# A change to a kernel

A Trainium2 kernel in raw Bass. Each change is traced through the code before it is run; then its result is given, and at the end why.

## The inputs

From the reference program:

~~~python
kernel_name = 'mk_audio_tower_d1_tok_aud1d512_r4_7c423b'
~~~

The reference program's inputs, by name, type and shape:

~~~text
x: float32 [64, 20000]
L0_attn_W_slow: float32 [2576, 128]
L0_attn_W_out: float32 [128, 512]
L0_attn_ln_gamma: float32 [128]
L0_attn_ln_beta: float32 [128]
L0_ffn_gate_w: float32 [8, 128]
L0_ffn_gate_b: float32 [8]
L0_ffn_sw1: float32 [2, 512, 128]
L0_ffn_sb1: float32 [2, 512]
L0_ffn_sw2: float32 [2, 128, 512]
L0_ffn_sb2: float32 [2, 128]
L0_ffn_rw1: float32 [8, 512, 128]
L0_ffn_rb1: float32 [8, 512]
L0_ffn_rw2: float32 [8, 128, 512]
L0_ffn_rb2: float32 [8, 128]
~~~

## The kernel

This version passes the check below. Parts that the changes do not touch are left out, as marked.

~~~python
from contextlib import ExitStack
import concourse.bass as bass
import numpy as np
from concourse import mybir
F32 = mybir.dt.float32
ALU = mybir.AluOpType
ACT = mybir.ActivationFunctionType
AX_X = mybir.AxisListType.X
P = 128
S, NF = 64, 158
LEN = 20000
HOP = 128
IN = 128
H, D = 8, 64
HD = H * D
NE, NSH, F = 8, 2, 512
EXPERTS = NE + NSH
FC = F // P
TILES = 80
REAL_TILES = NF // 2
# ... lines 21 to 32 stand in the diff
        def ps(name, shape):
            return ctx.enter_context(nc.psum_tensor(name, shape, F32))
        def sem(name):
            return ctx.enter_context(nc.semaphore(name))
        wslow = sb("wslow", [P, PROJ])
        mdct = sb("mdct", [P, 2, IN])
        gamma = sb("gamma", [P, 1])
        beta = sb("beta", [P, 1])
        masks = sb("masks", [P, 3, P])
        ident, mask_strict, mask_causal = masks[:, 0, :], masks[:, 1, :], masks[:, 2, :]
        minus_half = sb("minus_half", [P, 1])
        frames = sb("frames", [P, 3 * S])
        stats = sb("stats", [P, 2, 6])
        meanvar = sb("meanvar", [P, 2, 2])
        vareps = sb("vareps", [P, 2])
        rstd = sb("rstd", [P, 2])
# ... lines 49 to 54 left out
        rate = sb("rate", [P, 2 * H])
        rowmax = sb("rowmax", [P, 3, H])
        rowsum = sb("rowsum", [P, 3, H])
        rowinv = sb("rowinv", [P, 3, H])
        expd = sb("expd", [P, 3, HD])
        soft = sb("soft", [P, 3, HD])
        values = sb("values", [P, 2, HD])
        kqT = sb("kqT", [P, H // 2, 2, P])
        rkT = sb("rkT", [P, H // 2, P])
        PX = [sb(f"PX{u}", [P, 4, 192]) for u in range(UNITS)]
        Q = [sb(f"Q{u}", [P, 4, P]) for u in range(UNITS)]
# ... lines 66 to 71 stand in the diff
        held = sem("held")
        consts_in = sem("consts_in")
        half_set = sem("half_set")
        frames_in = sem("frames_in")
        ab_full = sem("ab_full")
        stats_ok = sem("stats_ok")
        meanvar_ok = sem("meanvar_ok")
        vareps_ok = sem("vareps_ok")
        rstd_ok = sem("rstd_ok")
# ... lines 81 to 86 left out
        rate_ok = sem("rate_ok")
        rowmax_ok = sem("rowmax_ok")
        shifted_ok = sem("shifted_ok")
        exp_ok = sem("exp_ok")
        rowsum_ok = sem("rowsum_ok")
        rowinv_ok = sem("rowinv_ok")
        soft_ok = sem("soft_ok")
        values_ok = sem("values_ok")
        turned_ok = sem("turned_ok")
        pxp_full = sem("pxp_full")
        power0_ok = sem("power0_ok")
        x0_ok = sem("x0_ok")
# ... lines 99 to 103 left out
        w_ok = sem("w_ok")
        z_ok = sem("z_ok")
        res_out = sem("res_out")
# ... lines 107 to 123 stand in the diff
            def load_frames(j):
                if not (isinstance(j, int) and j == 0):
                    sp.wait_ge(ab_full, 11 * (j - 1) + 1)
                    sp.sem_inc(held, 1)
                sp.dma_start(frames[:], frames_d[:, bass.ds(j * 2 * S, 3 * S)]).then_inc(frames_in, 16)
            def per_chain(dram, j, w):
                return dram.rearrange("(j w) h t d -> w j t h d", w=2)[w, bass.ds(j, 1), :, :, :]\
                    .rearrange("j t h d -> (j t) h d")
            def store_rk(j):
                sp.wait_ge(soft_ok, 3 * j + 3)
                sp.sem_inc(held, 1)
                for w in range(2):
                    sp.dma_start(per_chain(rk_d, j, w), soft[w * S:(w + 1) * S, 2, :]
                                 .rearrange("p (h d) -> p h d", h=H)).then_inc(rk_out, 16)
            def store_res(j):
                sp.wait_ge(res_ok, j + 1)
                sp.sem_inc(held, 1)
                sp.dma_start(res_d[bass.ds(j * P, P), :], res[:]).then_inc(res_out, 16)
            def prologue():
                for t, d in ((mdct[:], mdct_d), (masks[:], masks_d), (gamma[:], gamma_d), (beta[:], beta_d),
                             (wslow[:], wslow_d)):
                    sp.dma_start(t, d).then_inc(consts_in, 16)
                load_frames(0)
                store_res(0)
# ... lines 148 to 154 stand in the diff
                    store_rk(rest)
                if ln is not None:
                    store_res(ln)
                sp.wait_ge(w_ok, 12 * i + 12)
                sp.sem_inc(held, 1)
                for w in range(2):
                    sp.dma_start(per_chain(u_d, i, w), W[w * S:(w + 1) * S, 2:4, :, :]
                                 .rearrange("p u h d -> p (u h) d")).then_inc(u_out, 16)
                sp.wait_ge(z_ok, 2 * i + 2)
                sp.sem_inc(held, 1)
# ... lines 165 to 175 stand in the diff
                c = COL[name]
                n = 2 * H if name == "b" else HD
                pe.matmul(ab[slot][:, 0:n], normedT[:], wslow[:, c:c + n], start=True, stop=True)\
                    .then_inc(ab_full, 1)
            def frame_products(j):
                pe.wait_ge(frames_in, 16 * (j + 1))
                if not (isinstance(j, int) and j == 0):
                    pe.wait_ge(turned_ok, 3 * j)
                pe.matmul(ab[0][:, 0:IN], frames[:, 0:P], mdct[:, 0, :], start=True, stop=False)
                pe.matmul(ab[0][:, 0:IN], frames[:, S:S + P], mdct[:, 1, :], start=False, stop=True)\
                    .then_inc(ab_full, 1)
# ... lines 187 to 268 left out
            def horner(i, k, u):
# ... lines 270 to 278 left out
                for n in range(4):
                    rhs = PX[u][:, n, P:192] if k == 0 else W[:, u, n, :]
                    last = pe.matmul(tbp[u % 2][:, n * D:(n + 1) * D], Q[u][:, n, :], rhs, start=True, stop=True)
                last.then_inc(tbp_full, 1)
            def read_out(i):
                for u in range(2):
                    pe.wait_ge(w_ok, 12 * i + 11 + u)
                    for n in range(4):
                        last = pe.matmul(tbp[u][:, n * D:(n + 1) * D], AT[:, 4 * u + n, :], W[:, u, n, :],
                                         start=True, stop=True)
                    last.then_inc(tbp_full, 1)
            def round_(i, level):
                product(i, level, 0)
                product(i, level, 1)
                turn_power(i, level, 0)
                product(i, level, 2)
                turn_power(i, level, 1)
                product(i, level, 3)
                turn_power(i, level, 2)
                turn_power(i, level, 3)
            def prologue():
# ... lines 300 to 303 left out
                project_rk_v(0)
                project_rv(0)
                turn_keys(0)
# ... lines 307 to 313 stand in the diff
                    project_bkq(rest)
                round_(i, 0)
                if rest is not None:
                    project_rk_v(rest)
                round_(i, 1)
                if rest is not None:
                    project_rv(rest)
                round_(i, 2)
                if rest is not None:
                    turn_keys(rest)
                for u in range(UNITS):
                    product(i, 3, u)
                if ln is not None:
                    frame_products(ln)
                for u in range(UNITS):
                    horner(i, 0, u)
                for u in range(UNITS):
                    horner(i, 1, u)
                if ln is not None:
                    turn_normed(ln)
                for u in range(UNITS):
                    horner(i, 2, u)
# ... lines 336 to 342 stand in the diff
                dve.bn_stats(stats[:, n, :], src).then_inc(stats_ok, 1)
                dve.wait_ge(stats_ok, 2 * j + n + 1)
                dve.sem_inc(held, 1)
                dve.bn_aggr(meanvar[:, n, :], stats[:, n, :]).then_inc(meanvar_ok, 1)
                dve.wait_ge(meanvar_ok, 2 * j + n + 1)
                dve.tensor_scalar(vareps[:, n:n + 1], meanvar[:, n, 1:2], EPS, None, ALU.add).then_inc(vareps_ok, 1)
            def norm1_stats(j):
                dve.wait_ge(ab_full, 11 * j + 1)
                norm_stats(j, 0, ab[0][:, 0:IN])
            def norm1(j):
                dve.wait_ge(rstd_ok, 2 * j + 1)
# ... lines 354 to 364 left out
            def rates(j):
                dve.wait_ge(bexp_ok, j + 1)
                dve.tensor_scalar(bexp1[:], bexp[:], 1.0, None, ALU.add).then_inc(bexp1_ok, 1)
                dve.wait_ge(bexp1_ok, j + 1)
                dve.reciprocal(rate[:], bexp1[:]).then_inc(rate_ok, 1)
            def shift(j, n, slot, use):
                src = ab[slot][:, 0:HD].rearrange("p (h d) -> p h d", h=H)
                dve.wait_ge(ab_full, 11 * j + use)
                dve.tensor_reduce(rowmax[:, n, :], src, AX_X, ALU.max).then_inc(rowmax_ok, 1)
                dve.wait_ge(rowmax_ok, 3 * j + n + 1)
                if not (isinstance(j, int) and j == 0):
                    dve.wait_ge(soft_ok, 3 * (j - 1) + n + 1)
# ... lines 377 to 412 stand in the diff
                dve.tensor_tensor(x, head_cols(u % 2, 192)[:, :, :, P:192], x, ALU.add).then_inc(added_ok, 1)
            def copy_q(i, level, u):
                dve.wait_ge(tbp_full, 30 * i + 4 * (level + 1) + u + 1)
                dve.tensor_copy(Q[u][:].rearrange("p n c -> p (n c)"), tbp[u % 2][:]).then_inc(qdve_ok, 1)
            def add_w(i, k, u):
                dve.wait_ge(tbp_full, 30 * i + 16 + 4 * k + u + 1)
                if k == 0 and u == 2 and not (isinstance(i, int) and i == 0):
# ... lines 420 to 432 stand in the diff
                norm1_stats(0)
                norm1(0)
                norm2(0)
                rates(0)
# ... lines 437 to 482 stand in the diff
                act.wait_ge(ab_full, 11 * j + 2)
                act.activation(normedT[:], ab[1][:, 0:P], ACT.Identity, bias=beta[:], scale=gamma[:])\
                    .then_inc(normedT_ok, 1)
            def exp_rates(j):
                act.wait_ge(ab_full, 11 * j + 3)
                act.activation(bexp[:], ab[0][:, 0:2 * H], ACT.Exp, scale=-1.0).then_inc(bexp_ok, 1)
            def exp_rows(j, n):
                act.wait_ge(shifted_ok, 3 * j + n + 1)
                act.activation(expd[:, n, :], expd[:, n, :], ACT.Exp).then_inc(exp_ok, 1)
            def copy_turned(j):
                for n in range(3):
                    act.wait_ge(ab_full, 11 * j + 9 + n)
                    dst = kqT[:, :, n, :] if n < 2 else rkT[:]
                    act.copy(dst, ab[n % 2][:].rearrange("p (c t) -> p c t", c=H // 2)).then_inc(turned_ok, 1)
            def copy_power(i, level, u):
                act.wait_ge(added_ok, 16 * i + 4 * level + u + 1)
                dst = PX[u][:, :, 0:P] if level < 3 else Q[u][:]
                act.copy(heads(dst), head_cols(u % 2, 192)[:, :, :, 0:P]).then_inc(power_ok, 1)
            def copy_q(i, level, u):
                act.wait_ge(tbp_full, 30 * i + 4 * (level + 1) + u + 1)
                act.copy(Q[u][:].rearrange("p n c -> p (n c)"), tbp[u % 2][:]).then_inc(qact_ok, 1)
            def copy_z(i):
                if not (isinstance(i, int) and i == 0):
                    act.wait_ge(z_out, 32 * i)
# ... lines 507 to 517 stand in the diff
                exp_rates(0)
                for n in range(3):
# ... lines 520 to 562 stand in the diff
                    pool.wait_ge(w_ok, 12 * j)
                pool.sem_inc(held, 1)
                for u in range(UNITS):
# ... lines 566 to 737 stand in the diff
            return ctx.enter_context(nc.sbuf_tensor(name, shape, F32))
        def ps(name, shape):
            return ctx.enter_context(nc.psum_tensor(name, shape, F32))
        def sem(name):
            return ctx.enter_context(nc.semaphore(name))
        T = BATCH * P
        N = TILES // BATCH
# ... lines 745 to 752 left out
        minus_half = sb("minus_half3", [P, BATCH])
# ... lines 754 to 759 left out
        vareps = sb("vareps3", [P, BATCH])
        rstd = sb("rstd3", [P, BATCH])
# ... lines 762 to 783 left out
        held = sem("held3")
# ... lines 785 to 794 left out
        vareps_ok = sem("vareps_ok3")
        rstd_ok = sem("rstd_ok3")
# ... lines 797 to 813 left out
        def schedule(eng, body):
            body(0)
            with eng.Fori(1, N - 1) as i:
                body(i)
            body(N - 1)
        block = ctx.enter_context(nc.Block())
# ... lines 820 to 933 left out
        def _(act):
            def body(i):
                for k in range(BATCH):
                    act.wait_ge(hsp_full, BATCH * i + k + 1)
                    if k >= 2:
                        act.wait_ge(op_full, BATCH * i + k - 1)
                    act.copy(hsT[:, k % 2, :, :].rearrange("p c t -> p (c t)"), tp[k % 2][:]).then_inc(hsT_ok, 1)
                act.wait_ge(x2p_full, i + 1)
                act.copy(x2T[:], tp[0][:]).then_inc(x2T_ok, 1)
                act.wait_ge(router, ROUTER * i + 3)
                act.activation(lexp[:].rearrange("p k e -> p (k e)"), logit[:].rearrange("p k e -> p (k e)"),
                               ACT.Exp).then_inc(lexp_ok, 1)
                for e in range(EXPERTS):
                    for f in range(FC):
                        n = e * FC + f
                        act.wait_ge(up_full, EXPERTS * FC * i + n + 1)
                        if f == 0 and e >= 2:
                            act.wait_ge(dn_full, EXPERTS * i + e - 1)
                        act.activation(hid[e % 2][:, f, :], up[n % 3][:], ACT.Gelu, bias=b1[:, n:n + 1])\
                            .then_inc(hid_ok, 1)
            act.wait_ge(weights_in, 16 * len(weights))
            schedule(act, body)
        @block.gpsimd
        def _(pool):
            def body(i):
                pool.wait_ge(vareps_ok, i + 1)
                pool.tensor_tensor(rstd[:], vareps[:], minus_half[:], ALU.pow).then_inc(rstd_ok, 1)
            pool.wait_ge(consts_ok, 2)
            schedule(pool, body)
        @block.vector
        def _(dve):
# ... lines 965 to 998 left out
            def route(i):
# ... lines 1000 to 1016 left out
                for k in range(BATCH):
                    last = dve.max(top[:, k, :], prob[:, k, :])
# ... lines 1019 to 1043 left out
            dve.memset(minus_half[:], -0.5).then_inc(consts_ok, 1)
# ... lines 1045 to 1047 left out
            schedule(dve, body)
def audio_tower(nc, frames, mdct, wslow, gamma, beta, masks, wout, gatew, gateb, w1, b1, w2, b2, ident, out):
    chain_shape = [FRAMES, H, S, D]
    res_d = nc.dram_tensor("res_scratch", [TILES * P, IN], F32, kind="Internal").ap()
    rk_d = nc.dram_tensor("rk_scratch", chain_shape, F32, kind="Internal").ap()
# ... lines 1053 to 1060 stand in the diff
    half = length // 2
    f32 = np.float32
    n = np.arange(length, dtype=f32) + f32(0.5)
    k = f32(np.pi / half) * n[:half]
# ... lines 1065 to 1076 left out
def kernel(x, L0_attn_W_slow, L0_attn_W_out, L0_attn_ln_gamma, L0_attn_ln_beta, L0_ffn_gate_w, L0_ffn_gate_b,
# ... lines 1078 to 1085 left out
    frames = xp.reshape(S, blocks, HOP).transpose(2, 1, 0).reshape(HOP, blocks * S)
    mdct = mdct_matrix().reshape(2, HOP, IN).transpose(1, 0, 2)
    ws = arr(L0_attn_W_slow).reshape(H, 5 * D + 2, IN)
    part = [ws[:, n * D:(n + 1) * D].reshape(HD, IN) for n in (1, 0, 3, 2, 4)]
    wslow = np.concatenate(part + [ws[:, 5 * D], ws[:, 5 * D + 1]], 0).T
# ... lines 1091 to 1112 left out
~~~

## The check

Each version is built for the chip and then run in the instruction-level simulator with its race detector on. The run must end, and the outputs must be finite and agree with the reference within bounds. A version can fail by a data race, a semaphore race, a deadlock, NaN or inf, wrong values, a read of memory that it has not written, or a refusal by the build. The simulator fills memory that was never written with NaN and refuses most reads of bytes that still belong to an earlier tile.

## Change 1, to the kernel above

~~~diff
--- before.py
+++ after.py
@@ -21,12 +21,14 @@
 FRAMES = 2 * TILES
 UNITS = 4
 GROUP = 16
-PAIRS = FRAMES // GROUP // 2
+GROUPS = FRAMES // GROUP
+GT = GROUP // 2
+TS = S // GT
 BATCH = 4
 EPS = 1e-5
 COL = {"k": 0, "q": HD, "rk": 2 * HD, "v": 3 * HD, "rv": 4 * HD, "b": 5 * HD}
 PROJ = 5 * HD + 2 * H
-def delta_rule_tiles(nc, frames_d, mdct_d, wslow_d, gamma_d, beta_d, masks_d, res_d, rk_d, u_d, z_d):
+def tiles_and_recurrence(nc, frames_d, mdct_d, wslow_d, gamma_d, beta_d, masks_d, res_d, rk_d, u_d, z_d, h_d):
     with ExitStack() as ctx:
         def sb(name, shape):
             return ctx.enter_context(nc.sbuf_tensor(name, shape, F32))
@@ -66,6 +68,17 @@
         W = sb("W", [P, UNITS, 4, D])
         AT = sb("AT", [P, H, P])
         zrow = sb("zrow", [P, HD])
+        K = sb("K", [P, S, D])
+        U = sb("U", [P, S, D])
+        Z = sb("Z", [P, S, D])
+        prod = sb("prod", [P, S, D])
+        expo = sb("expo", [P, D])
+        shifted = sb("shifted", [P, D])
+        scores = sb("scores", [P, S])
+        read = sb("read", [P, D])
+        hmax = sb("hmax", [P, 1])
+        esum = sb("esum", [P, 1])
+        einv = sb("einv", [P, 1])
         ab = [ps(f"ab{n}", [P, 512]) for n in range(2)]
         pxp = [ps(f"pxp{n}", [P, 2, 512]) for n in range(2)]
         tbp = [ps(f"tbp{n}", [P, 512]) for n in range(2)]
@@ -107,17 +120,45 @@
         rk_out = sem("rk_out")
         u_out = sem("u_out")
         z_out = sem("z_out")
+        loaded = [sem(f"loaded{c}") for c in range(2)]
+        h_out = sem("h_out")
+        start_ok = sem("start_ok")
+        kprod_pool = sem("kprod_pool")
+        uprod_pool = sem("uprod_pool")
+        kprod_ok = sem("kprod_ok")
+        score_ok = sem("score_ok")
+        uprod_ok = sem("uprod_ok")
+        read_ok = sem("read_ok")
+        h_ok = sem("h_ok")
+        hmax_ok = sem("hmax_ok")
+        hshift_ok = sem("hshift_ok")
+        hexp_ok = sem("hexp_ok")
+        einv_ok = sem("einv_ok")
+        def pool_rows(t):
+            return 0 if t < 8 else (t + 1) // 2
+        POOL_FIRST = 8
+        POOL_STEPS = S - POOL_FIRST
         def head_cols(slot, width):
             return pxp[slot][:, :, 0:2 * width].rearrange("p b (j c) -> p b j c", j=2)
         def heads(t):
             return t.rearrange("p (b j) c -> p b j c", b=2)
-        def schedule(eng, prologue, body):
+        def schedule(eng, prologue, body, between, alone):
             prologue()
-            body(0, 1, 2)
-            with eng.Fori(1, TILES - 2) as i:
-                body(i, i + 1, i + 2)
-            body(TILES - 2, TILES - 1, None)
-            body(TILES - 1, None, None)
+            body(0, 1, 2, None, None)
+            with eng.Fori(1, GT) as i:
+                body(i, i + 1, i + 2, None, None)
+            between(0)
+            with eng.Fori(0, GROUPS - 2) as x:
+                for k in range(GT):
+                    i = (x + 1) * GT + k
+                    body(i, i + 1, i + 2, x, k)
+                between(x + 1)
+            for k in range(GT):
+                i = TILES - GT + k
+                body(i, i + 1 if i + 1 < TILES else None, i + 2 if i + 2 < TILES else None, GROUPS - 2, k)
+            between(GROUPS - 1)
+            for k in range(GT):
+                alone(GROUPS - 1, k)
         block = ctx.enter_context(nc.Block())
         @block.sync
         def _(sp):
@@ -148,7 +189,34 @@
                 load_frames(1)
                 store_rk(0)
                 store_res(1)
-            def body(i, rest, ln):
+            def chains(dram, x, t, n):
+                return dram.rearrange("(x b) h t d -> x (b h) (t d)", b=GROUP)[
+                    bass.ds(x, 1), :, t * D:(t + n) * D].rearrange("x p f -> (x p) f")
+            def load_group(x):
+                for s, per_tile in ((rk_out, 32), (u_out, 32), (z_out, 32)):
+                    sp.wait_ge(s, per_tile * GT * (x + 1))
+                    sp.sem_inc(held, 1)
+                if not (isinstance(x, int) and x == 0):
+                    sp.wait_ge(read_ok, S * x)
+                    sp.sem_inc(held, 1)
+                    sp.wait_ge(h_out, 16 * GT * x)
+                    sp.sem_inc(held, 1)
+                for c, (t, n) in enumerate(((0, TS), (TS, S - TS))):
+                    for sbuf, dram in ((K, rk_d), (U, u_d), (Z, z_d)):
+                        sp.dma_start(sbuf[:, t:t + n, :].rearrange("p t d -> p (t d)"), chains(dram, x, t, n))\
+                            .then_inc(loaded[c], 16)
+            def store_h(x, k):
+                sp.wait_ge(h_ok, S * x + TS * (k + 1))
+                sp.sem_inc(held, 1)
+                if k == GT - 1:
+                    sp.wait_ge(read_ok, S * x + S)
+                    sp.sem_inc(held, 1)
+                else:
+                    sp.wait_ge(hshift_ok, (S - 1) * x + TS * (k + 1))
+                    sp.sem_inc(held, 1)
+                sp.dma_start(chains(h_d, x, TS * k, TS), Z[:, TS * k:TS * (k + 1), :].rearrange("p t d -> p (t d)"))\
+                    .then_inc(h_out, 16)
+            def body(i, rest, ln, x, k):
                 if ln is not None:
                     load_frames(ln)
                 if rest is not None:
@@ -165,11 +233,14 @@
                 for w in range(2):
                     sp.dma_start(per_chain(z_d, i, w), zrow[w * S:(w + 1) * S, :]
                                  .rearrange("p (h d) -> p h d", h=H)).then_inc(z_out, 16)
-            schedule(sp, prologue, body)
+                if k is not None:
+                    store_h(x, k)
+            schedule(sp, prologue, body, load_group, store_h)
             sp.wait_ge(res_out, 16 * TILES)
             sp.wait_ge(rk_out, 32 * TILES)
             sp.wait_ge(u_out, 32 * TILES)
             sp.wait_ge(z_out, 32 * TILES)
+            sp.wait_ge(h_out, 16 * GT * GROUPS)
         @block.tensor
         def _(pe):
             def project(j, name, slot):
@@ -307,7 +378,7 @@
                 frame_products(1)
                 turn_normed(1)
                 grams(0)
-            def body(i, rest, ln):
+            def body(i, rest, ln, x, k):
                 for u in range(UNITS):
                     turn_power(i, -1, u)
                 if rest is not None:
@@ -336,7 +407,7 @@
                 read_out(i)
                 if rest is not None:
                     grams(rest)
-            schedule(pe, prologue, body)
+            schedule(pe, prologue, body, lambda x: None, lambda x, k: None)
         @block.vector
         def _(dve):
             def norm_stats(j, n, src):
@@ -377,36 +448,35 @@
                 dve.tensor_tensor(expd[:, n, :].rearrange("p (h d) -> p h d", h=H), src,
                                   rowmax[:, n, :].unsqueeze(2).to_broadcast([P, H, D]), ALU.subtract)\
                     .then_inc(shifted_ok, 1)
-            def scale_values(j):
-                for n in range(2):
-                    dve.wait_ge(ab_full, 11 * j + 7 + n)
-                    if n == 0:
-                        dve.wait_ge(rate_ok, j + 1)
-                        if not (isinstance(j, int) and j == 0):
-                            dve.wait_ge(x0_ok, 4 * j)
-                    dve.tensor_tensor(values[:, n, :].rearrange("p (h d) -> p h d", h=H),
-                                      ab[n][:, 0:HD].rearrange("p (h d) -> p h d", h=H),
-                                      rate[:, n * H:(n + 1) * H].unsqueeze(2).to_broadcast([P, H, D]), ALU.mult)\
-                        .then_inc(values_ok, 1)
+            def scale_values(j, n):
+                dve.wait_ge(ab_full, 11 * j + 7 + n)
+                if n == 0:
+                    dve.wait_ge(rate_ok, j + 1)
+                    if not (isinstance(j, int) and j == 0):
+                        dve.wait_ge(x0_ok, 4 * j)
+                dve.tensor_tensor(values[:, n, :].rearrange("p (h d) -> p h d", h=H),
+                                  ab[n][:, 0:HD].rearrange("p (h d) -> p h d", h=H),
+                                  rate[:, n * H:(n + 1) * H].unsqueeze(2).to_broadcast([P, H, D]), ALU.mult)\
+                    .then_inc(values_ok, 1)
             def sums(j, n):
                 dve.wait_ge(exp_ok, 3 * j + n + 1)
                 dve.tensor_reduce(rowsum[:, n, :], expd[:, n, :].rearrange("p (h d) -> p h d", h=H), AX_X, ALU.add)\
                     .then_inc(rowsum_ok, 1)
                 dve.wait_ge(rowsum_ok, 3 * j + n + 1)
                 dve.reciprocal(rowinv[:, n, :], rowsum[:, n, :]).then_inc(rowinv_ok, 1)
-            def mask_grams(j):
-                for u in range(UNITS):
-                    dve.wait_ge(pxp_full, 20 * j + u + 1)
-                    g = head_cols(u % 2, 256 if u < 2 else P)
-                    if u < 2:
-                        dve.tensor_tensor(AT[:, 4 * u:4 * u + 4, :].rearrange("p (j b) c -> p b j c", b=2), g[:, :, :, P:256],
-                                          mask_causal.unsqueeze(1).unsqueeze(1).to_broadcast([P, 2, 2, P]), ALU.mult)
-                    for n in range(4):
-                        c = (u // 2) * H + 4 * (u % 2) + n
-                        last = dve.scalar_tensor_tensor(out=PX[u][:, n, 0:P], in0=g[:, n % 2, n // 2, 0:P],
-                                                        scalar=rate[:, c:c + 1], in1=mask_strict,
-                                                        op0=ALU.mult, op1=ALU.mult)
-                    last.then_inc(power0_ok, 1)
+            def mask_grams(j, u):
+                dve.wait_ge(pxp_full, 20 * j + u + 1)
+                g = head_cols(u % 2, 256 if u < 2 else P)
+                if u < 2:
+                    dve.tensor_tensor(AT[:, 4 * u:4 * u + 4, :].rearrange("p (j b) c -> p b j c", b=2),
+                                      g[:, :, :, P:256],
+                                      mask_causal.unsqueeze(1).unsqueeze(1).to_broadcast([P, 2, 2, P]), ALU.mult)
+                for n in range(4):
+                    c = (u // 2) * H + 4 * (u % 2) + n
+                    last = dve.scalar_tensor_tensor(out=PX[u][:, n, 0:P], in0=g[:, n % 2, n // 2, 0:P],
+                                                    scalar=rate[:, c:c + 1], in1=mask_strict,
+                                                    op0=ALU.mult, op1=ALU.mult)
+                last.then_inc(power0_ok, 1)
             def add_x(i, level, u):
                 dve.wait_ge(pxp_full, 20 * i + 4 + 4 * level + u + 1)
                 x = heads(PX[u][:, :, P:192])
@@ -420,13 +490,48 @@
                     dve.wait_ge(u_out, 32 * i)
                 dve.tensor_tensor(W[:, u, :, :], tbp[u % 2][:, 0:4 * D].rearrange("p (n d) -> p n d", n=4),
                                   PX[u][:, :, P:192], ALU.add).then_inc(w_ok, 1)
-            def round_(i, level):
-                add_x(i, level, 0)
-                add_x(i, level, 1)
-                copy_q(i, level, 0)
-                add_x(i, level, 2)
-                copy_q(i, level, 1)
-                add_x(i, level, 3)
+            def key_products(x, t):
+                n, m = t + 1, pool_rows(t)
+                if t in (0, TS):
+                    dve.wait_ge(loaded[t // TS], 48 * (x + 1))
+                if t == 0:
+                    dve.memset(expo[:], 1.0)
+                    dve.memset(einv[:], 1.0 / D).then_inc(start_ok, 1)
+                    dve.wait_ge(start_ok, x + 1)
+                else:
+                    dve.wait_ge(hexp_ok, (S - 1) * x + t)
+                    dve.reciprocal(einv[:], esum[:]).then_inc(einv_ok, 1)
+                dve.tensor_tensor(prod[:, m:n, :], K[:, m:n, :], expo[:].unsqueeze(1).to_broadcast([P, n - m, D]),
+                                  ALU.mult).then_inc(kprod_ok, 1)
+            def value_products(x, t):
+                n, m = t + 1, pool_rows(t)
+                dve.wait_ge(kprod_ok, S * x + t + 1)
+                if m:
+                    dve.wait_ge(kprod_pool, POOL_STEPS * x + t - POOL_FIRST + 1)
+                dve.tensor_reduce(scores[:, 0:n], prod[:, 0:n, :], AX_X, ALU.add).then_inc(score_ok, 1)
+                dve.wait_ge(score_ok, S * x + t + 1)
+                dve.tensor_tensor(prod[:, m:n, :], U[:, m:n, :], scores[:, m:n].unsqueeze(2)
+                                  .to_broadcast([P, n - m, D]), ALU.mult).then_inc(uprod_ok, 1)
+            def state(x, t):
+                n, m = t + 1, pool_rows(t)
+                dve.wait_ge(uprod_ok, S * x + t + 1)
+                if m:
+                    dve.wait_ge(uprod_pool, POOL_STEPS * x + t - POOL_FIRST + 1)
+                dve.tensor_reduce(read[:], prod[:, 0:n, :].rearrange("p s d -> p d s"), AX_X, ALU.add)\
+                    .then_inc(read_ok, 1)
+                dve.wait_ge(read_ok, S * x + t + 1)
+                if t:
+                    dve.wait_ge(einv_ok, (S - 1) * x + t)
+                dve.scalar_tensor_tensor(out=Z[:, t, :], in0=read[:], scalar=einv[:], in1=Z[:, t, :],
+                                         op0=ALU.mult, op1=ALU.add).then_inc(h_ok, 1)
+                if t < S - 1:
+                    dve.wait_ge(h_ok, S * x + t + 1)
+                    dve.tensor_reduce(hmax[:], Z[:, t, :], AX_X, ALU.max).then_inc(hmax_ok, 1)
+                    dve.wait_ge(hmax_ok, (S - 1) * x + t + 1)
+                    dve.tensor_scalar(shifted[:], Z[:, t, :], hmax[:], None, ALU.subtract).then_inc(hshift_ok, 1)
+            def part(x, k, n):
+                if k is not None:
+                    (key_products, value_products, state)[n % 3](x, TS * k + n // 3)
             def prologue():
                 dve.memset(minus_half[:], -0.5).then_inc(half_set, 1)
                 dve.wait_ge(consts_in, 16 * 5)
@@ -437,46 +542,107 @@
                 shift(0, 0, 1, 4)
                 shift(0, 1, 0, 5)
                 shift(0, 2, 1, 6)
-                scale_values(0)
+                scale_values(0, 0)
+                scale_values(0, 1)
                 for n in range(3):
                     sums(0, n)
                 norm1_stats(1)
                 norm1(1)
                 norm2(1)
-                mask_grams(0)
-            def body(i, rest, ln):
+                for u in range(UNITS):
+                    mask_grams(0, u)
+            def body(i, rest, ln, x, k):
                 copy_q(i, -1, 0)
                 copy_q(i, -1, 1)
                 if rest is not None:
                     rates(rest)
                     shift(rest, 0, 1, 4)
-                round_(i, 0)
+                add_x(i, 0, 0)
+                add_x(i, 0, 1)
+                copy_q(i, 0, 0)
+                part(x, k, 0)
+                add_x(i, 0, 2)
+                copy_q(i, 0, 1)
+                part(x, k, 1)
+                add_x(i, 0, 3)
                 if rest is not None:
                     shift(rest, 1, 0, 5)
+                part(x, k, 2)
+                if rest is not None:
                     shift(rest, 2, 1, 6)
-                round_(i, 1)
-                if rest is not None:
-                    scale_values(rest)
-                    for n in range(3):
-                        sums(rest, n)
-                round_(i, 2)
-                for u in range(UNITS):
-                    add_x(i, 3, u)
+                part(x, k, 3)
+                add_x(i, 1, 0)
+                add_x(i, 1, 1)
+                part(x, k, 4)
+                copy_q(i, 1, 0)
+                add_x(i, 1, 2)
+                part(x, k, 5)
+                copy_q(i, 1, 1)
+                add_x(i, 1, 3)
+                part(x, k, 6)
+                if rest is not None:
+                    scale_values(rest, 0)
+                part(x, k, 7)
+                if rest is not None:
+                    scale_values(rest, 1)
+                    sums(rest, 0)
+                part(x, k, 8)
+                if rest is not None:
+                    sums(rest, 1)
+                    sums(rest, 2)
+                part(x, k, 9)
+                add_x(i, 2, 0)
+                add_x(i, 2, 1)
+                part(x, k, 10)
+                copy_q(i, 2, 0)
+                add_x(i, 2, 2)
+                part(x, k, 11)
+                copy_q(i, 2, 1)
+                add_x(i, 2, 3)
+                part(x, k, 12)
+                add_x(i, 3, 0)
+                add_x(i, 3, 1)
+                part(x, k, 13)
+                add_x(i, 3, 2)
+                add_x(i, 3, 3)
+                part(x, k, 14)
                 if ln is not None:
                     norm1_stats(ln)
-                for u in range(UNITS):
-                    add_w(i, 0, u)
+                part(x, k, 15)
+                add_w(i, 0, 0)
+                add_w(i, 0, 1)
+                part(x, k, 16)
+                add_w(i, 0, 2)
+                add_w(i, 0, 3)
+                part(x, k, 17)
                 if ln is not None:
                     norm1(ln)
-                for u in range(UNITS):
-                    add_w(i, 1, u)
+                part(x, k, 18)
+                add_w(i, 1, 0)
+                add_w(i, 1, 1)
+                part(x, k, 19)
+                add_w(i, 1, 2)
+                add_w(i, 1, 3)
+                part(x, k, 20)
                 if ln is not None:
                     norm2(ln)
-                for u in range(UNITS):
-                    add_w(i, 2, u)
-                if rest is not None:
-                    mask_grams(rest)
-            schedule(dve, prologue, body)
+                add_w(i, 2, 0)
+                add_w(i, 2, 1)
+                part(x, k, 21)
+                add_w(i, 2, 2)
+                add_w(i, 2, 3)
+                part(x, k, 22)
+                if rest is not None:
+                    mask_grams(rest, 0)
+                    mask_grams(rest, 1)
+                part(x, k, 23)
+                if rest is not None:
+                    mask_grams(rest, 2)
+                    mask_grams(rest, 3)
+            def alone(x, k):
+                for n in range(3 * TS):
+                    part(x, k, n)
+            schedule(dve, prologue, body, lambda x: None, alone)
         @block.scalar
         def _(act):
             def scale_normedT(j):
@@ -507,11 +673,10 @@
                 for u in range(2):
                     act.wait_ge(tbp_full, 30 * i + 28 + u + 1)
                     act.copy(zrow[:, u * 4 * D:(u + 1) * 4 * D], tbp[u][:, 0:4 * D]).then_inc(z_ok, 1)
-            def round_(i, level):
-                for u in range(UNITS):
-                    copy_power(i, level, u)
-                copy_q(i, level, 2)
-                copy_q(i, level, 3)
+            def exp_state(x, k, n):
+                if k is not None and TS * k + n < S - 1:
+                    act.wait_ge(hshift_ok, (S - 1) * x + TS * k + n + 1)
+                    act.activation(expo[:], shifted[:], ACT.Exp, accum_out=esum[:]).then_inc(hexp_ok, 1)
             def prologue():
                 act.wait_ge(consts_in, 16 * 5)
                 scale_normedT(0)
@@ -520,43 +685,58 @@
                     exp_rows(0, n)
                 copy_turned(0)
                 scale_normedT(1)
-            def body(i, rest, ln):
+            def body(i, rest, ln, x, k):
                 copy_q(i, -1, 2)
                 copy_q(i, -1, 3)
                 if rest is not None:
                     exp_rates(rest)
                     exp_rows(rest, 0)
-                round_(i, 0)
+                for u in range(UNITS):
+                    copy_power(i, 0, u)
+                copy_q(i, 0, 2)
+                copy_q(i, 0, 3)
                 if rest is not None:
                     exp_rows(rest, 1)
+                exp_state(x, k, 0)
+                if rest is not None:
                     exp_rows(rest, 2)
-                round_(i, 1)
-                round_(i, 2)
+                for level in (1, 2):
+                    for u in range(3):
+                        copy_power(i, level, u)
+                    exp_state(x, k, 2 * level - 1)
+                    copy_power(i, level, 3)
+                    copy_q(i, level, 2)
+                    copy_q(i, level, 3)
+                    if level == 1:
+                        exp_state(x, k, 2)
                 if rest is not None:
                     copy_turned(rest)
                 for u in range(UNITS):
                     copy_power(i, 3, u)
+                for n in (4, 5, 6):
+                    exp_state(x, k, n)
                 if ln is not None:
                     scale_normedT(ln)
                 copy_z(i)
-            schedule(act, prologue, body)
+                exp_state(x, k, 7)
+            def alone(x, k):
+                for n in range(TS):
+                    exp_state(x, k, n)
+            schedule(act, prologue, body, lambda x: None, alone)
         @block.gpsimd
         def _(pool):
-            def rstds(j):
-                for n in range(2):
-                    pool.wait_ge(vareps_ok, 2 * j + n + 1)
-                    pool.tensor_tensor(rstd[:, n:n + 1], vareps[:, n:n + 1], minus_half[:], ALU.pow)\
-                        .then_inc(rstd_ok, 1)
-            def normalise(j):
-                if not (isinstance(j, int) and j == 0):
+            def rstd_of(j, n):
+                pool.wait_ge(vareps_ok, 2 * j + n + 1)
+                pool.tensor_tensor(rstd[:, n:n + 1], vareps[:, n:n + 1], minus_half[:], ALU.pow).then_inc(rstd_ok, 1)
+            def normalise(j, n):
+                if n == 0 and not (isinstance(j, int) and j == 0):
                     pool.wait_ge(turned_ok, 3 * j)
                     pool.wait_ge(rk_out, 32 * j)
-                for n in range(3):
-                    pool.wait_ge(rowinv_ok, 3 * j + n + 1)
-                    pool.tensor_tensor(soft[:, n, :].rearrange("p (h d) -> p h d", h=H),
-                                       expd[:, n, :].rearrange("p (h d) -> p h d", h=H),
-                                       rowinv[:, n, :].unsqueeze(2).to_broadcast([P, H, D]), ALU.mult)\
-                        .then_inc(soft_ok, 1)
+                pool.wait_ge(rowinv_ok, 3 * j + n + 1)
+                pool.tensor_tensor(soft[:, n, :].rearrange("p (h d) -> p h d", h=H),
+                                   expd[:, n, :].rearrange("p (h d) -> p h d", h=H),
+                                   rowinv[:, n, :].unsqueeze(2).to_broadcast([P, H, D]), ALU.mult)\
+                    .then_inc(soft_ok, 1)
             def start_x(j):
                 pool.wait_ge(values_ok, 2 * j + 2)
                 if not (isinstance(j, int) and j == 0):
@@ -566,172 +746,51 @@
                     c = (u % 2) * 4 * D
                     pool.tensor_copy(PX[u][:, :, P:192], values[:, u // 2, c:c + 4 * D]
                                      .rearrange("p (n d) -> p n d", n=4)).then_inc(x0_ok, 1)
+            def products(x, k, n):
+                if k is None or not pool_rows(TS * k + n // 2):
+                    return
+                t = TS * k + n // 2
+                m = pool_rows(t)
+                if n % 2 == 0:
+                    if t == POOL_FIRST:
+                        pool.wait_ge(loaded[1], 48 * (x + 1))
+                    pool.wait_ge(hexp_ok, (S - 1) * x + t)
+                    pool.tensor_tensor(prod[:, 0:m, :], K[:, 0:m, :], expo[:].unsqueeze(1).to_broadcast([P, m, D]),
+                                       ALU.mult).then_inc(kprod_pool, 1)
+                else:
+                    pool.wait_ge(score_ok, S * x + t + 1)
+                    pool.tensor_tensor(prod[:, 0:m, :], U[:, 0:m, :], scores[:, 0:m].unsqueeze(2)
+                                       .to_broadcast([P, m, D]), ALU.mult).then_inc(uprod_pool, 1)
             def prologue():
                 pool.wait_ge(half_set, 1)
-                rstds(0)
-                normalise(0)
-                rstds(1)
+                rstd_of(0, 0)
+                rstd_of(0, 1)
+                for n in range(3):
+                    normalise(0, n)
+                rstd_of(1, 0)
+                rstd_of(1, 1)
                 start_x(0)
-            def body(i, rest, ln):
-                if rest is not None:
-                    normalise(rest)
-                if ln is not None:
-                    rstds(ln)
+            def body(i, rest, ln, x, k):
+                for n in range(6):
+                    products(x, k, n)
+                for n in range(3):
+                    if rest is not None:
+                        normalise(rest, n)
+                    products(x, k, 6 + n)
+                products(x, k, 9)
+                for n in range(2):
+                    if ln is not None:
+                        rstd_of(ln, n)
+                    products(x, k, 10 + 2 * n)
+                    products(x, k, 11 + 2 * n)
+                products(x, k, 14)
+                products(x, k, 15)
                 if rest is not None:
                     start_x(rest)
-            schedule(pool, prologue, body)
-def recurrence(nc, rk_d, u_d, z_d, h_d):
-    with ExitStack() as ctx:
-        def sb(name, shape):
-            return ctx.enter_context(nc.sbuf_tensor(name, shape, F32))
-        def sem(name):
-            return ctx.enter_context(nc.semaphore(name))
-        CH = 4
-        TS = S // CH
-        K = [sb(f"K{g}", [P, S, D]) for g in range(2)]
-        U = [sb(f"U{g}", [P, S, D]) for g in range(2)]
-        Z = [sb(f"Z{g}", [P, S, D]) for g in range(2)]
-        prod = [sb(f"prod{g}", [P, S, D]) for g in range(2)]
-        expo = [sb(f"expo{g}", [P, D]) for g in range(2)]
-        shifted = [sb(f"shifted{g}", [P, D]) for g in range(2)]
-        scores = [sb(f"scores{g}", [P, S]) for g in range(2)]
-        read = [sb(f"read{g}", [P, D]) for g in range(2)]
-        small = [sb(f"small{g}", [P, 3]) for g in range(2)]
-        held = sem("held")
-        loaded = [sem(f"loaded{c}") for c in range(CH)]
-        stored = sem("stored")
-        start_ok = [sem(f"start_ok{g}") for g in range(2)]
-        kprod_pool = [sem(f"kprod_pool{g}") for g in range(2)]
-        kprod_dve = [sem(f"kprod_dve{g}") for g in range(2)]
-        score_ok = [sem(f"score_ok{g}") for g in range(2)]
-        uprod_pool = [sem(f"uprod_pool{g}") for g in range(2)]
-        uprod_dve = [sem(f"uprod_dve{g}") for g in range(2)]
-        read_ok = [sem(f"read_ok{g}") for g in range(2)]
-        h_ok = [sem(f"h_ok{g}") for g in range(2)]
-        max_ok = [sem(f"max_ok{g}") for g in range(2)]
-        shift_ok = [sem(f"shift_ok{g}") for g in range(2)]
-        exp_ok = [sem(f"exp_ok{g}") for g in range(2)]
-        inv_ok = [sem(f"inv_ok{g}") for g in range(2)]
-        def pool_rows(t):
-            return 0 if t < 8 else (9 * (t + 1)) // 16
-        POOL_STEPS = sum(pool_rows(t) > 0 for t in range(S))
-        DVE_FIRST = S - POOL_STEPS
-        def chains(dram, pair, g, c):
-            return dram.rearrange("(x g b) h t d -> g x (b h) (t d)", g=2, b=GROUP)[
-                g, bass.ds(pair, 1), :, c * TS * D:(c + 1) * TS * D].rearrange("x p f -> (x p) f")
-        def rows(t3, c):
-            return t3[:, c * TS:(c + 1) * TS, :].rearrange("p t d -> p (t d)")
-        block = ctx.enter_context(nc.Block())
-        @block.sync
-        def _(sp):
-            def pair(x):
-                first = isinstance(x, int) and x == 0
-                for c in range(CH):
-                    if not first and c == 0:
-                        for g in range(2):
-                            sp.wait_ge(read_ok[g], S * x)
-                            sp.sem_inc(held, 1)
-                        sp.wait_ge(stored, 32 * CH * x)
-                        sp.sem_inc(held, 1)
-                    for g in range(2):
-                        for t, d in ((K, rk_d), (U, u_d), (Z, z_d)):
-                            sp.dma_start(rows(t[g], c), chains(d, x, g, c)).then_inc(loaded[c], 16)
-                for c in range(CH):
-                    for g in range(2):
-                        sp.wait_ge(h_ok[g], S * x + (c + 1) * TS)
-                        sp.sem_inc(held, 1)
-                        if c == CH - 1:
-                            sp.wait_ge(shift_ok[g], S * x + S)
-                            sp.sem_inc(held, 1)
-                        sp.dma_start(chains(h_d, x, g, c), rows(Z[g], c)).then_inc(stored, 16)
-            pair(0)
-            with sp.Fori(1, PAIRS) as x:
-                pair(x)
-            sp.wait_ge(stored, 32 * CH * PAIRS)
-        @block.gpsimd
-        def _(pool):
-            def pair(x):
-                for t in range(DVE_FIRST, S):
-                    n = pool_rows(t)
-                    done = POOL_STEPS * x + t - DVE_FIRST
-                    if t % TS == 0 or t == DVE_FIRST:
-                        pool.wait_ge(loaded[t // TS], 96 * (x + 1))
-                    for g in range(2):
-                        pool.wait_ge(exp_ok[g], S * x + t)
-                        pool.wait_ge(read_ok[g], S * x + t)
-                        pool.tensor_tensor(prod[g][:, 0:n, :], K[g][:, 0:n, :],
-                                           expo[g][:].unsqueeze(1).to_broadcast([P, n, D]), ALU.mult)\
-                            .then_inc(kprod_pool[g], 1)
-                    for g in range(2):
-                        pool.wait_ge(score_ok[g], S * x + t + 1)
-                        pool.tensor_tensor(prod[g][:, 0:n, :], U[g][:, 0:n, :],
-                                           scores[g][:, 0:n].unsqueeze(2).to_broadcast([P, n, D]), ALU.mult)\
-                            .then_inc(uprod_pool[g], 1)
-            pair(0)
-            with pool.Fori(1, PAIRS) as x:
-                pair(x)
-        @block.vector
-        def _(dve):
-            def pair(x):
-                for g in range(2):
-                    if not (isinstance(x, int) and x == 0):
-                        dve.wait_ge(exp_ok[g], S * x)
-                    dve.memset(expo[g][:], 1.0)
-                    dve.memset(small[g][:, 2:3], 1.0 / D).then_inc(start_ok[g], 1)
-                for t in range(S):
-                    n = t + 1
-                    m = pool_rows(t)
-                    done = POOL_STEPS * x + t - DVE_FIRST + 1
-                    if t % TS == 0:
-                        dve.wait_ge(loaded[t // TS], 96 * (x + 1))
-                    for g in range(2):
-                        if t == 0:
-                            dve.wait_ge(start_ok[g], x + 1)
-                        else:
-                            dve.wait_ge(exp_ok[g], S * x + t)
-                            dve.reciprocal(small[g][:, 2:3], small[g][:, 1:2]).then_inc(inv_ok[g], 1)
-                        dve.tensor_tensor(prod[g][:, m:n, :], K[g][:, m:n, :],
-                                          expo[g][:].unsqueeze(1).to_broadcast([P, n - m, D]), ALU.mult)\
-                            .then_inc(kprod_dve[g], 1)
-                        dve.wait_ge(kprod_dve[g], S * x + t + 1)
-                        if m:
-                            dve.wait_ge(kprod_pool[g], done)
-                        dve.tensor_reduce(scores[g][:, 0:n], prod[g][:, 0:n, :], AX_X, ALU.add)\
-                            .then_inc(score_ok[g], 1)
-                    for g in range(2):
-                        dve.wait_ge(score_ok[g], S * x + t + 1)
-                        dve.tensor_tensor(prod[g][:, m:n, :], U[g][:, m:n, :],
-                                          scores[g][:, m:n].unsqueeze(2).to_broadcast([P, n - m, D]), ALU.mult)\
-                            .then_inc(uprod_dve[g], 1)
-                        dve.wait_ge(uprod_dve[g], S * x + t + 1)
-                        if m:
-                            dve.wait_ge(uprod_pool[g], done)
-                        dve.tensor_reduce(read[g][:], prod[g][:, 0:n, :].rearrange("p s d -> p d s"), AX_X, ALU.add)\
-                            .then_inc(read_ok[g], 1)
-                        dve.wait_ge(read_ok[g], S * x + t + 1)
-                        if t:
-                            dve.wait_ge(inv_ok[g], (S - 1) * x + t)
-                        dve.scalar_tensor_tensor(out=Z[g][:, t, :], in0=read[g][:], scalar=small[g][:, 2:3],
-                                                 in1=Z[g][:, t, :], op0=ALU.mult, op1=ALU.add).then_inc(h_ok[g], 1)
-                        dve.wait_ge(h_ok[g], S * x + t + 1)
-                        dve.tensor_reduce(small[g][:, 0:1], Z[g][:, t, :], AX_X, ALU.max).then_inc(max_ok[g], 1)
-                        dve.wait_ge(max_ok[g], S * x + t + 1)
-                        dve.tensor_scalar(shifted[g][:], Z[g][:, t, :], small[g][:, 0:1], None, ALU.subtract)\
-                            .then_inc(shift_ok[g], 1)
-            pair(0)
-            with dve.Fori(1, PAIRS) as x:
-                pair(x)
-        @block.scalar
-        def _(act):
-            def pair(x):
-                for t in range(S):
-                    for g in range(2):
-                        act.wait_ge(shift_ok[g], S * x + t + 1)
-                        act.activation(expo[g][:], shifted[g][:], ACT.Exp, accum_out=small[g][:, 1:2])\
-                            .then_inc(exp_ok[g], 1)
-            pair(0)
-            with act.Fori(1, PAIRS) as x:
-                pair(x)
+            def alone(x, k):
+                for n in range(2 * TS):
+                    products(x, k, n)
+            schedule(pool, prologue, body, lambda x: None, alone)
 def feed_forward(nc, h_d, res_d, wout_d, gatew_d, gateb_d, w1_d, b1_d, w2_d, b2_d, ident_d, out):
     with ExitStack() as ctx:
         def sb(name, shape):
@@ -1053,8 +1112,7 @@
     u_d = nc.dram_tensor("u_scratch", chain_shape, F32, kind="Internal").ap()
     z_d = nc.dram_tensor("z_scratch", chain_shape, F32, kind="Internal").ap()
     h_d = nc.dram_tensor("h_scratch", chain_shape, F32, kind="Internal").ap()
-    delta_rule_tiles(nc, frames, mdct, wslow, gamma, beta, masks, res_d, rk_d, u_d, z_d)
-    recurrence(nc, rk_d, u_d, z_d, h_d)
+    tiles_and_recurrence(nc, frames, mdct, wslow, gamma, beta, masks, res_d, rk_d, u_d, z_d, h_d)
     feed_forward(nc, h_d, res_d, wout, gatew, gateb, w1, b1, w2, b2, ident, out)
 def mdct_matrix():
     length = 2 * HOP
~~~

### Trace

1. Hunks in order.
- Constants: `PAIRS` goes; `GROUPS` = 10, `GT` = 8, `TS` = 8 arrive; the function is renamed.
- SBUF: `K`, `U`, `Z`, `prod` (16 KiB per partition each) and small tiles.
- Semaphores `loaded[0..1]`, `h_out`, `start_ok` … `einv_ok`; `pool_rows`; new `schedule`.
- sync: `load_group`, `store_h`. tensor: signature only.
- vector: split helpers, three recurrence parts per step, 24 slots per tile. scalar: `exp_state`. gpsimd: `products`, split `normalise` and `rstd_of`.
- The separate `recurrence` and its call go.

2. Schedule. Body 0 and `Fori(1, GT)` run tiles 0–7 with `k` None. `between(0)` loads group 0. The loop x = 0..7 runs tiles 8–71 with group x, and `between(x + 1)` loads groups 1–8. The tail runs tiles 72–79 with group 8, `between(9)` loads group 9, and `alone(9, k)` does 64 steps. Largest `ln` in the loop is 73; the tail guards give None at 78 and 79. Every tile and group appears once.

3. Slot coverage. Vector calls part 0 to 23 in order; part 3s, 3s+1, 3s+2 are key, value and state of step s. Scalar calls `exp_state` 0; 1 and 2 (level 1); 3 (level 2); 4, 5, 6; 7. Gpsimd calls products 0–5, 6–8, 9, 10–13, 14, 15. None is missing or doubled.

4. Does a group load read DRAM too early, or meet a mixed semaphore? Before group 0, `sp.wait_ge(s, per_tile * GT * (x + 1))` asks 256. For `u_out` and `z_out` exactly 8 tiles × 32 were issued. `rk_out` also has tile 8 (`store_rk(rest)` in body 7), so 288 may be in flight. The Trainium skill's DMA page warns that two DMAs sharing a semaphore can fill each other's count. Here gpsimd's `pool.wait_ge(rk_out, 32 * j)` with j = 8 precedes `soft_ok` 25–27, which `store_rk(8)` waits for. So 256 landed before tile 8's stores issue. Closed.

5. Reloading `K`, `U`, `Z`. For x = 1 sync waits `read_ok` 64 and `h_out` 128 (8 stores × 16). Read 64 follows `uprod_pool` and both key products, so all reads of `K` and `U` ended. The `Z` reads by `hmax` and `shifted` at t = 62 precede `hexp_ok` 63, awaited by key 63. `Z[63]` is written before `h_ok` 64, which the last store awaits. Closed. `loaded[c]` gets 3 × 16 = 48 per group, and both consumers passed their waits before the next load issues.

6. Counts. `hexp_ok`, `hshift_ok`, `hmax_ok`, `einv_ok` rise 63 per group; waits use (S − 1)·x + t. Scalar skips t = 63 by `TS * k + n < S - 1`. `score_ok`, `read_ok`, `h_ok`, `kprod_ok`, `uprod_ok` rise 64. Gpsimd steps run t = 8..63, 56 = `POOL_STEPS`; at t = 8 the wait is 56x + 1, at t = 63 56x + 56. `store_h` at k = 7 uses `read_ok` since no shift 64 exists. All agree.

7. `prod` split. t = 7: m = 0. t = 8: m = 4, gpsimd rows 0–3, vector 4–8. t = 63: m = 32. Union is 0..n−1. The old explicit gpsimd wait on `read_ok` is gone: may gpsimd overwrite `prod` while the previous read reduces? It waits `hexp_ok` 63x + t; that exp waits shift t, which vector issues after waiting `read_ok` for t − 1. Ordered. The second overwrite waits `score_ok`, after the reduce. At t = 8 gpsimd waits only `loaded[1]`, but rows 0–3 belong to `loaded[0]`; vector waited that at t = 0 before the shifts behind `hexp_ok`. Covered.

8. Same-engine vector hazards. The Trainium skill's VectorE page says that the DRAIN after every DVE op does not make a same-engine read-after-write safe. `scores`, `read`, `hmax`, `Z`, `prod`, `einv` each have a completion wait before the dependent read. At t = 0, `einv`'s memset carries `start_ok` and `expo`'s memset precedes it on the strict FIFO queue, where the next operation waits for the pipe to empty. `expo` from the former group is free: vector awaited its key product and gpsimd's. `einv`'s last reader is covered by `loaded[0]`, whose load follows `h_ok` through `h_out`. `shifted` and `esum` are rewritten only after `hexp_ok` and `einv_ok` respectively.

9. Deadlock, first third of a body (tile 8 onward). Key 1 needs E0. Scalar reaches E0 after level 0 copies and `exp_rows(rest, 1)`; level 0 adds and `shift(rest, 1)` precede state 0 on vector. `shift(rest, 2)` needs tensor's rk projection after round 0, independent of E0. E1 sits after `copy_power(1, 2)`, whose `add_x(1, 2)` precedes state 1. `copy_q(1, 1)` and `add_x(1, 3)` need `copy_power(1, 1)`, before E1. E2 follows `copy_q(1, 3)`; tensor's turns need tbp freed by `copy_q(1, 0)` and `copy_q(1, 1)`, both earlier. No cycle.

10. Middle. Gpsimd product 6 follows `normalise(rest, 0)`, which needs `sums(rest, 0)` before state 2. Product 7 follows normalise 1, and product 8 normalise 2; sums 1 and 2 precede key 3. `turn_keys(rest)` on tensor precedes level-3 products and needs all `soft_ok`: normalise 2 waits behind product 7, which needs only value 3. `add_x(3, 0)` comes after that. E4 follows `copy_power(3, 3)`, whose add precedes state 4. No cycle.

11. Norms. Product 10 follows `rstd_of(ln, 0)`, fed by `norm1_stats` before key 5. Product 12 follows `rstd_of(ln, 1)`, and value 6 needs product 12. Suspicion: is the second `vareps` produced before value 6? `norm1(ln)` stands before key 6, `norm2(ln)` after state 6. If the second statistics lived in `norm2`, vector and gpsimd would block each other. Lines 354–364 are left out, so the printed lines do not settle this. What is printed is a separate `norm1_stats` ahead of `norm1`, and `norm1` beginning with `rstd_ok` 2j + 1. No printed line shows a cycle, so this stays a residual risk.

12. End of the body. `turn_normed` needs `norm2` after state 6; scalar's `scale_normedT` follows E6, available after state 6. Key 7 needs E6. `mask_grams(rest, 0/1)` need tensor's `read_out` and grams, which need `add_w(2, 3)`, placed before value 7. `copy_z` needs `read_out` only, then E7 needs state 7. `start_x(rest)` follows product 15, needing value 7, and W is complete by then. Sync's `store_h` and `load_group` wait on work that does not need their own later DMAs; `load_frames` for the next body comes after them, needed only in that body. No cycle.

13. Operands and space. Gpsimd touches SBUF only; all new tiles start at partition 0, so vector pairs share a quadrant. New tiles add about 65 KiB. The printed older tiles come to roughly 70 KiB, so the 208 KiB usable is far away. The `chains` pattern puts 128 chains in dim 0, matching `K[:, t:t+n, :]`, all contiguous.

14. Weighing. The riskiest new access is gpsimd's overwrite of `prod`, closed by `pool.wait_ge(hexp_ok, (S - 1) * x + t)`; the riskiest schedule point is `rstd_of(ln, 1)` before product 12, which rests on unseen lines. No fault follows from the printed code. The forecast is that the version passes; a hang at step 11's point is the first alternative.

Verdict before the run: it passes the check (chance of passing: 83 in 100).

### Result

The version passed the check.

## Why change 1 passed

A near version failed with a data race:

~~~text
RaceCondition: Single-core race (core 0)
WRITE(einv) without proper synchronization with prior op READ(einv) which is DVE instruction #10920, but this WRITE is only synchronized with DVE instructions through #10919.
Prior Instruction I-14905 : DVE TensorScalarPtr wait:S[einv_ok]>=567 out=[dt.float32@Z_set+4032:[[4096, 128], [1, 64]]] in=[dt.float32@read_set:[[64, 128], [1, 64]], dt.float32@einv_set:[[1, 128], [1, 1]], dt.float32@Z_set+4032:[[4096, 128], [1, 64]]] op0=AluOpType.mult reverse0=False op1=AluOpType.add reverse1=False apply_transpose=False is_tensor_scalar_addr=False is_scalar_tensor_tensor=True is_tensor_tensor_scan=False negate_second_output=False  update:S[h_ok]++1
[cut]
~~~

From that version to this one:

~~~diff
--- before.py
+++ after.py
@@ -493,4 +493,6 @@
             def key_products(x, t):
                 n, m = t + 1, pool_rows(t)
+                if t in (0, TS):
+                    dve.wait_ge(loaded[t // TS], 48 * (x + 1))
                 if t == 0:
                     dve.memset(expo[:], 1.0)
@@ -500,6 +502,4 @@
                     dve.wait_ge(hexp_ok, (S - 1) * x + t)
                     dve.reciprocal(einv[:], esum[:]).then_inc(einv_ok, 1)
-                if t in (0, TS):
-                    dve.wait_ge(loaded[t // TS], 48 * (x + 1))
                 dve.tensor_tensor(prod[:, m:n, :], K[:, m:n, :], expo[:].unsqueeze(1).to_broadcast([P, n - m, D]),
                                   ALU.mult).then_inc(kprod_ok, 1)
~~~

The place most easily broken is the group boundary on the vector engine. At t = 0 `dve.memset(einv[:], 1.0 / D)` overwrites a scalar that the former group's last `scalar_tensor_tensor` reads. At t = 63 no vector wait on `h_ok` follows, since it stands under `if t < S - 1`.

The guard is `dve.wait_ge(loaded[t // TS], 48 * (x + 1))`, now ahead of the memset. The chain is: `h_ok` releases `store_h`, its DMA raises `h_out`, `load_group` waits `16 * GT * x`, and its DMAs raise `loaded[0]`.

The near version had that wait after the memset. Its message names the pair: `einv_ok` >= 567 is 63·8 + 63, and `Z_set+4032` is row 63, so the reader is group 8, step 63. The writer is likely the memset of group 9, in `alone`. There no tile work separates the two, because tile 79 has `rest` None. The checker counted vector work complete only through #10919, and the read is #10920.

The deciding rule comes from the message: a later vector write such as this memset needs an observed completion of the earlier vector read of the same bytes, though both run on one engine. The Trainium skill's VectorE page measures only stale read-after-write; this write-after-read on a chip is not run.

The trace in hindsight. The forecast was right. Step 8 decided it: "`einv`'s last reader is covered by `loaded[0]`, whose load follows `h_ok` through `h_out`". For x = 9 the counts hold: `h_ok` 576, `h_out` 1152, `loaded[0]` 480. Two steps give a false reason, though their conclusions hold. Step 8 says that the next vector operation waits for the pipe to empty, but the near version's message reports a vector write that is not ordered after an earlier vector read; the `expo` memset rests on `start_ok`, raised by the memset behind it. Step 12 says that `copy_z` needs `read_out` only, but it also has `act.wait_ge(z_out, 32 * i)`; the stores of the tile before raise that, and sync issues them ahead of that body's `store_h`, so no cycle follows. Step 14 ranked the `prod` overwrite as riskiest, while the near version's run shows the `einv` write as the one that broke. Step 11 rested on left-out lines for the second `vareps`; the pass settles that no hang arises there in the simulator. Steps 9 and 12 leaned partly on left-out tensor and vector lines, and the pass settles those too, in the simulator.

To carry over. When a recurrence is restarted for a new group, check that each reset of a small tile comes after a wait proving the former group's last read complete, especially where the last step skips its usual wait and no other work lies between.
